# Layer-normed graph propagation, eight steps as a matrix polynomial, with residual

A Trainium2 kernel in raw Bass, and a series of changes to it. Each change is traced through the code, then its result is given.

The kernel builds a node matrix `L` and powers of a feature matrix in `R` once, derives `LT`, `L2T`, `L3T` and the coefficient blocks `C` from them, and keeps operands as hi and lo parts so that three matmuls give one precise product. Samples are then taken in groups of four: each is normalized, passed through ReLU, transposed, and multiplied by `LT`, `L2T` and `C`, and each group is multiplied twice by `L3T`. TensorE writes the PSUM buffers `psW`, `psZ`, `psT` and `psS`; ScalarE writes the hi parts, VectorE the other lo parts and the sums into `xs`, GpSimd `ident`, `L_lo`, `g_terms` and the bias addition. SP and ScalarE issue the loads of the inputs, and SP stores each finished tile. Only the named semaphores order the five instruction streams.

## The inputs

The reference program's inputs, by name, type and shape:

~~~text
x: float32 [16, 512, 128]
adj: float32 [512, 512]
L0_gnn_alpha_train: float32 [512]
L0_gnn_w: float32 [128, 128]
L0_gnn_d: float32 [128]
L0_gnn_fc_in_w: float32 [128, 128]
L0_gnn_fc_in_b: float32 [128]
~~~

## The kernel

This version passes the check below.

~~~python
from contextlib import ExitStack
from math import comb
import concourse.bass as bass
from concourse import mybir
ALU = mybir.AluOpType
ACT = mybir.ActivationFunctionType
AX = mybir.AxisListType
F32 = mybir.dt.float32
F32R = mybir.dt.float32r
P = 128
STEPS = 8
DT = 1.0 / STEPS
EPS = 1e-5
GB = 4
def build(nc, x, adj, alpha, w, d, fc_w, fc_b, out):
    B, N, D = x.shape
    T = N // P
    G = B // GB
    assert D == P and N == T * P and GB * D == 512 and N == 512 and B == G * GB
    place = {3 * (2 - c) + s: (s, c) for s in range(3) for c in range(3)}
    x_dram = x.rearrange("b (p t) d -> b p (t d)", t=T)
    out_dram = out.rearrange("(g b) (p t) d -> g t p b d", b=GB, t=T)
    adj_dram = adj.rearrange("(p t) m -> t p m", t=T)
    with ExitStack() as ctx:
        def sb(name, shape, dt=F32):
            return ctx.enter_context(nc.sbuf_tensor(name, shape, dt))
        def psum(name, shape):
            return ctx.enter_context(nc.psum_tensor(name, shape, F32))
        def sem(name):
            return ctx.enter_context(nc.semaphore(name))
        def pair(name, shape):
            return sb(name + "_hi", shape, F32R), sb(name + "_lo", shape, F32R)
        xs = sb("xs", [P, B, T, D])
        ident = sb("ident", [P, P])
        ones, unused = sb("ones", [P, 1]), sb("unused", [P, 2])
        binom = sb("binom", [P, STEPS + 1])
        adj_sb = sb("adj_sb", [P, T, N])
        alpha_sb = sb("alpha_sb", [P, T])
        exp_alpha = sb("exp_alpha", [P, T])
        gate = sb("gate", [P, T])
        diag = sb("diag", [P, T])
        L = sb("L", [P, T, T, P])
        L_hi, L_lo = pair("L", [P, T, T, P])
        LT_hi, LT_lo = pair("LT", [P, T, N])
        L2T_hi, L2T_lo = pair("L2T", [P, T, N])
        L3T_hi, L3T_lo = pair("L3T", [P, T, N])
        w_sb = sb("w_sb", [P, P])
        d_sb = sb("d_sb", [P, 1])
        d_clip = sb("d_clip", [P, 1])
        wT = sb("wT", [P, P])
        wTd = sb("wTd", [P, P])
        fc_sb = sb("fc_sb", [P, P])
        b_rows = sb("b_rows", [P, P])
        R = sb("R", [P, STEPS + 1, P])
        C = sb("C", [P, 3, 3 * P])
        C_hi, C_lo = pair("C", [P, 3, 3 * P])
        u_col = sb("u_col", [P, T, 3])
        u_split = sb("u_split", [P, T, P], F32R)
        u_rows = sb("u_rows", [P, N])
        g_raw = sb("g_raw", [P, STEPS + 1])
        g_col = sb("g_col", [P, P])
        g_rows = sb("g_rows", [P, P])
        bias = sb("bias", [P, T * D])
        stats = sb("stats", [P, T, 6])
        halves, halves_apart, apart_sq = sb("halves", [P, T, 2]), sb("halves_apart", [P, T]), sb("apart_sq", [P, T])
        mean = sb("mean", [P, T])
        var_eps, std, rstd0, newton, rstd = (sb(n, [P, T]) for n in ("var_eps", "std", "rstd0", "newton", "rstd"))
        normed = [sb(f"normed{n}", [P, T, D]) for n in range(2)]
        x0 = [pair(f"x0_{n}", [P, T, D]) for n in range(2)]
        srcT = [[pair(f"src{s}T_{n}", [P, N]) for s in range(3)] for n in range(2)]
        q2_hi, q2_lo = pair("q2", [P, T, GB, D])
        g_terms = adj_sb[:].rearrange("p t n -> p (t n)")[:, 0:(STEPS + 1) * P].rearrange("p (k n) -> p k n", n=P)
        r1 = adj_sb[:].rearrange("p t (b d) -> p t b d", b=GB)
        y1_sum = [sb(f"y1_sum{n}", [P, GB * D]) for n in range(2)]
        y1_hi, y1_lo = (a[:].rearrange("p t c q -> p t (c q)") for a in (L_hi, L_lo))
        psW = psum("psW", [P, T, 512])
        psZ = psum("psZ", [P, 2, 512])
        psT = psum("psT", [P, 512])
        psS = psum("psS", [P, 512])
        adj_in = [sem(f"adj_in{t}") for t in range(T)]
        alpha_in, w_in, d_in, fc_in, b_in = (sem(n) for n in ("alpha_in", "w_in", "d_in", "fc_in", "b_in"))
        x_in = [sem(f"x_in{j}") for j in range(GB)]
        zeros_set, ident_set, r0_set, binom_set = (sem(n) for n in ("zeros_set", "ident_set", "r0_set", "binom_set"))
        ones_set, u_zero = sem("ones_set"), sem("u_zero")
        exp_set, gate_chain, gate_set = sem("exp_set"), sem("gate_chain"), sem("gate_set")
        L_scaled, L_set, L_hi_set, L_lo_set = sem("L_scaled"), sem("L_set"), sem("L_hi_set"), sem("L_lo_set")
        LT_done, LT_hi_set, LT_lo_set = sem("LT_done"), sem("LT_hi_set"), sem("LT_lo_set")
        L2T_done, L2T_hi_set, L2T_lo_set = sem("L2T_done"), sem("L2T_hi_set"), sem("L2T_lo_set")
        L3T_done, L3T_hi_set, L3T_lo_set = sem("L3T_done"), sem("L3T_hi_set"), sem("L3T_lo_set")
        d_set, wT_done, wTd_set = sem("d_set"), sem("wT_done"), sem("wTd_set")
        R_done, R_set = sem("R_done"), sem("R_set")
        FR_done, FR_set, C_sum, C_hi_set, C_lo_set = sem("FR_done"), sem("FR_set"), sem("C_sum"), sem("C_hi_set"), sem("C_lo_set")
        g_terms_set, g_raw_set, g_set, g_rows_done, g_rows_set = sem("g_terms_set"), sem("g_raw_set"), sem("g_set"), sem("g_rows_done"), sem("g_rows_set")
        u_chain, u_split_set, u_rows_done, u_rows_set = sem("u_chain"), sem("u_split_set"), sem("u_rows_done"), sem("u_rows_set")
        u_cols_done, bias_done, bias_set = sem("u_cols_done"), sem("bias_done"), sem("bias_set")
        ln_chain, std_set, normed_set, x0_hi_set, x0_lo_set = sem("ln_chain"), sem("std_set"), sem("normed_set"), sem("x0_hi_set"), sem("x0_lo_set")
        xT_done, xT_hi_set, xT_lo_set = sem("xT_done"), sem("xT_hi_set"), sem("xT_lo_set")
        z_done, z_hi_set, z_lo_set = sem("z_done"), sem("z_hi_set"), sem("z_lo_set")
        c_done, q2_lo_set, c_hi_set, c_lo_set, bias_added = sem("c_done"), sem("q2_lo_set"), sem("c_hi_set"), sem("c_lo_set"), sem("bias_added")
        y1_done, y1_sum_set, y1_hi_set, y1_lo_set = sem("y1_done"), sem("y1_sum_set"), sem("y1_hi_set"), sem("y1_lo_set")
        y_done, y_set, stored = sem("y_done"), sem("y_set"), sem("stored")
        WARM_UP = 5
        LN = 9
        LN_VAR = 5
        block = ctx.enter_context(nc.Block())
        @block.sync
        def _(sp):
            sp.dma_start(w_sb[:], w).then_inc(w_in, 16)
            sp.dma_start(alpha_sb[:], alpha.rearrange("(p t) -> p t", t=T)).then_inc(alpha_in, 16)
            for t in range(T):
                sp.dma_start(adj_sb[:, t, :], adj_dram[t]).then_inc(adj_in[t], 16)
            for j in range(GB):
                sp.dma_start(xs[:, j, :, :], x_dram[j]).then_inc(x_in[j], 16)
            with sp.Fori(1, G) as g:
                for j in range(GB):
                    sp.wait_ge(x_in[j], 16 * g)
                    sp.dma_start(xs[:, bass.ds(GB * g + j, 1), :, :],
                                 x_dram[bass.ds(GB * g + j, 1)].rearrange("o p n -> (o p) n")).then_inc(x_in[j], 16)
            with sp.Fori(0, G) as g:
                for t in range(T):
                    sp.wait_ge(y_set, T * g + t + 1)
                    sp.dma_start(out_dram[bass.ds(g, 1), t].rearrange("o p b d -> (o p) b d"),
                                 xs[:, bass.ds(GB * g, GB), t, :]).then_inc(stored, 16)
            sp.wait_ge(stored, 16 * G * T)
        @block.gpsimd
        def _(pool):
            nc.gpsimd.memset(ident[:], 0.0).then_inc(zeros_set, 1)
            pool.wait_ge(zeros_set, 1)
            nc.gpsimd.affine_select(out=ident[:], in_=ident[:], compare_op=ALU.not_equal, fill=1.0, base=0,
                                    pattern=[[-1, P]], channel_multiplier=1).then_inc(ident_set, 1)
            pool.wait_ge(ident_set, 1)
            nc.gpsimd.tensor_copy(R[:, STEPS, :], ident[:]).then_inc(r0_set, 1)
            for k in range(STEPS + 1):
                ins = nc.gpsimd.memset(binom[:, k:k + 1], float(comb(STEPS, k)))
            ins.then_inc(binom_set, 1)
            for t in range(T):
                pool.wait_ge(L_hi_set, t + 1)
                nc.gpsimd.tensor_tensor(L_lo[:, t], L[:, t], L_hi[:, t].bitcast(F32), ALU.subtract).then_inc(L_lo_set, 1)
            pool.wait_ge(R_set, 4)
            pool.wait_ge(b_in, 16)
            pool.wait_ge(L_set, T)
            pool.wait_ge(r0_set, 1)
            nc.gpsimd.tensor_tensor(g_terms, R[:], b_rows[:].rearrange("p (o n) -> p o n", o=1)
                                    .to_broadcast([P, STEPS + 1, P]), ALU.mult).then_inc(g_terms_set, 1)
            def group(g):
                for j in range(GB):
                    pool.wait_ge(c_lo_set, 2 * (GB * g + j) + 2)
                    xb = xs[:, bass.ds(GB * g + j, 1), :, :].rearrange("p o t d -> p (o t d)")
                    nc.gpsimd.tensor_tensor(xb, xb, bias[:], ALU.add).then_inc(bias_added, 1)
            pool.wait_ge(bias_set, 1)
            with pool.Fori(0, G) as g:
                group(g)
        @block.scalar
        def _(act):
            act.dma_start(d_sb[:], d.rearrange("(p o) -> p o", o=1)).then_inc(d_in, 16)
            act.wait_ge(ones_set, 1)
            nc.scalar.activation(unused[:, 0:1], ones[:], ACT.Exp)
            act.dma_start(fc_sb[:], fc_w).then_inc(fc_in, 16)
            act.dma_start(b_rows[:], fc_b.partition_broadcast(P)).then_inc(b_in, 16)
            act.wait_ge(alpha_in, 16)
            nc.scalar.activation(exp_alpha[:], alpha_sb[:], ACT.Exp, scale=-1.0).then_inc(exp_set, 1)
            nc.scalar.activation(unused[:, 1:2], ones[:], ACT.Sqrt)
            def power_of_r(n, lo, hi):
                act.wait_ge(R_done, n)
                nc.scalar.activation(R[:, lo:hi, :], psS[:, 0:(hi - lo) * P], ACT.Copy).then_inc(R_set, 1)
            def split_L(t):
                act.wait_ge(L_set, t + 1)
                nc.scalar.activation(L_hi[:, t], L[:, t], ACT.Copy).then_inc(L_hi_set, 1)
            def power_hi(done, count, hi, hi_set, t):
                act.wait_ge(done, count)
                nc.scalar.activation(hi[:, t, :], psW[:, t, :], ACT.Copy).then_inc(hi_set, 1)
            def fr_scaled(n):
                act.wait_ge(FR_done, n + 1)
                for k in range(3 * n, 3 * n + 3):
                    s, c = place[k]
                    ins = nc.scalar.activation(C[:, s, c * P:(c + 1) * P], psS[:, (k - 3 * n) * P:(k - 3 * n + 1) * P],
                                               ACT.Copy, scale=float(comb(STEPS, k)))
                ins.then_inc(FR_set, 1)
            def deviation(i):
                act.wait_ge(ln_chain, LN * i + LN_VAR)
                nc.scalar.activation(std[:], var_eps[:], ACT.Sqrt).then_inc(std_set, 1)
            def x0_hi(i, n):
                act.wait_ge(normed_set, i + 1)
                if not (isinstance(i, int) and i < 2):
                    act.wait_ge(z_done, 2 * i - 2)
                nc.scalar.activation(x0[n][0][:], normed[n][:], ACT.Relu).then_inc(x0_hi_set, 1)
            def xT_hi(i, n):
                act.wait_ge(xT_done, i + 1)
                nc.scalar.activation(srcT[n][0][0][:], psT[:], ACT.Relu).then_inc(xT_hi_set, 1)
            def z_hi(i, n, s):
                act.wait_ge(z_done, 2 * i + s)
                nc.scalar.activation(srcT[n][s][0][:], psZ[:, s - 1, :], ACT.Copy).then_inc(z_hi_set, 1)
            def c_hi(i, j):
                for h in range(2):
                    act.wait_ge(c_done, 2 * i + h + 1)
                    nc.scalar.activation(q2_hi[:, 2 * h:2 * h + 2, j, :], psW[:, 2 * h:2 * h + 2, 0:P], ACT.Copy)
                    nc.scalar.activation(r1[:, 2 * h:2 * h + 2, j, :], psW[:, 2 * h:2 * h + 2, P:2 * P],
                                         ACT.Copy).then_inc(c_hi_set, 1)
            def y1_hi_part(g):
                for t in range(T):
                    act.wait_ge(y1_sum_set, T * g + t + 1)
                    nc.scalar.activation(y1_hi[:, t], y1_sum[t % 2][:], ACT.Copy).then_inc(y1_hi_set, 1)
            def group(g, last=False):
                xT_hi(GB * g + 2, 0)
                z_hi(GB * g + 2, 0, 1)
                z_hi(GB * g + 2, 0, 2)
                c_hi(GB * g + 1, 1)
                xT_hi(GB * g + 3, 1)
                z_hi(GB * g + 3, 1, 1)
                z_hi(GB * g + 3, 1, 2)
                if not last:
                    deviation(GB * g + 4)
                c_hi(GB * g + 2, 2)
                if not last:
                    x0_hi(GB * g + 4, 0)
                    deviation(GB * g + 5)
                c_hi(GB * g + 3, 3)
                if not last:
                    x0_hi(GB * g + 5, 1)
                    deviation(GB * g + 6)
                    xT_hi(GB * g + 4, 0)
                    z_hi(GB * g + 4, 0, 1)
                    z_hi(GB * g + 4, 0, 2)
                    x0_hi(GB * g + 6, 0)
                    deviation(GB * g + 7)
                y1_hi_part(g)
                if not last:
                    xT_hi(GB * g + 5, 1)
                    z_hi(GB * g + 5, 1, 1)
                    z_hi(GB * g + 5, 1, 2)
                    x0_hi(GB * g + 7, 1)
                    c_hi(GB * g + 4, 0)
            power_of_r(1, 7, 8)
            power_of_r(2, 6, 7)
            split_L(0)
            power_of_r(3, 4, 6)
            split_L(1)
            split_L(2)
            power_of_r(4, 0, 4)
            power_hi(LT_done, 1, LT_hi, LT_hi_set, 0)
            power_hi(LT_done, 1, LT_hi, LT_hi_set, 1)
            split_L(3)
            power_hi(LT_done, 1, LT_hi, LT_hi_set, 2)
            power_hi(LT_done, 1, LT_hi, LT_hi_set, 3)
            fr_scaled(0)
            deviation(0)
            power_hi(L2T_done, 1, L2T_hi, L2T_hi_set, 0)
            fr_scaled(1)
            x0_hi(0, 0)
            power_hi(L2T_done, 2, L2T_hi, L2T_hi_set, 1)
            fr_scaled(2)
            deviation(1)
            power_hi(L2T_done, 3, L2T_hi, L2T_hi_set, 2)
            power_hi(L2T_done, 4, L2T_hi, L2T_hi_set, 3)
            x0_hi(1, 1)
            xT_hi(0, 0)
            z_hi(0, 0, 1)
            for t in range(T):
                power_hi(L3T_done, t + 1, L3T_hi, L3T_hi_set, t)
            act.wait_ge(C_sum, STEPS)
            nc.scalar.activation(C_hi[:], C[:], ACT.Copy).then_inc(C_hi_set, 1)
            deviation(2)
            z_hi(0, 0, 2)
            xT_hi(1, 1)
            z_hi(1, 1, 1)
            x0_hi(2, 0)
            z_hi(1, 1, 2)
            deviation(3)
            x0_hi(3, 1)
            c_hi(0, 0)
            with act.Fori(0, G - 1) as g:
                group(g)
            group(G - 1, last=True)
        @block.tensor
        def _(pe):
            def product(o, a, b, start, stop):
                nc.tensor.matmul(o, a[0], b[0], start=start, stop=False)
                nc.tensor.matmul(o, a[0], b[1], start=False, stop=False)
                return nc.tensor.matmul(o, a[1], b[0], start=False, stop=stop)
            def power_tile(b_hi, b_lo, t):
                for k in range(T):
                    ins = product(psW[:, t, :], (L_hi[:, k, t, :], L_lo[:, k, t, :]), (b_hi[:, k, :], b_lo[:, k, :]),
                                  k == 0, k == T - 1)
                return ins
            def transpose_x(i, n):
                pe.wait_ge(normed_set, i + 1)
                if not (isinstance(i, int) and i < 1):
                    pe.wait_ge(xT_lo_set, i)
                for t in range(T):
                    ins = nc.tensor.transpose(psT[:, t * P:(t + 1) * P], normed[n][:, t, :], ident[:])
                ins.then_inc(xT_done, 1)
            def make_z(i, n, s):
                if s == 1:
                    pe.wait_ge(x0_lo_set, i + 1)
                if not (isinstance(i, int) and i < 1):
                    pe.wait_ge(z_lo_set, 2 * i - 2 + s)
                lsT_hi, lsT_lo = (LT_hi, LT_lo) if s == 1 else (L2T_hi, L2T_lo)
                for m in range(T):
                    ins = product(psZ[:, s - 1, :], (x0[n][0][:, m, :], x0[n][1][:, m, :]),
                                  (lsT_hi[:, m, :], lsT_lo[:, m, :]), m == 0, m == T - 1)
                ins.then_inc(z_done, 1)
            def make_c(i, j, n):
                pe.wait_ge(xT_lo_set, i + 1)
                pe.wait_ge(z_lo_set, 2 * i + 2)
                for t in range(T):
                    if t % 2 == 0 and j > 0:
                        pe.wait_ge(c_lo_set, 2 * i - 1 + t // 2)
                    if t % 2 == 0 and j == 0 and not (isinstance(i, int) and i == 0):
                        pe.wait_ge(y_set, i - 2 + t)
                    nodes = slice(t * P, (t + 1) * P)
                    for s in range(3):
                        ins = product(psW[:, t, 0:3 * P], (srcT[n][s][0][:, nodes], srcT[n][s][1][:, nodes]),
                                      (C_hi[:, s, :], C_lo[:, s, :]), s == 0, s == 2)
                    if t % 2 == 1:
                        ins.then_inc(c_done, 1)
            def make_y1(g):
                for t in range(T):
                    if t % 2 == 0:
                        pe.wait_ge(c_lo_set, 2 * GB * g + 2 * GB - 1 + t // 2)
                    nodes = slice(t * P, (t + 1) * P)
                    for m in range(T):
                        if t == 0 and m % 2 == 0:
                            pe.wait_ge(q2_lo_set, 2 * GB * g + 2 * GB - 1 + m // 2)
                        ins = product(psW[:, t, :], (L3T_hi[:, m, nodes], L3T_lo[:, m, nodes]),
                                      (q2_hi[:, m], q2_lo[:, m]), m == 0, m == T - 1)
                    ins.then_inc(y1_done, 1)
            def make_y(g):
                for t in range(T):
                    nodes = slice(t * P, (t + 1) * P)
                    for m in range(T):
                        if t == 0:
                            pe.wait_ge(y1_lo_set, T * g + m + 1)
                        ins = product(psW[:, t, :], (L3T_hi[:, m, nodes], L3T_lo[:, m, nodes]),
                                      (y1_hi[:, m], y1_lo[:, m]), m == 0, m == T - 1)
                    ins.then_inc(y_done, 1)
            def group(g, last=False):
                transpose_x(GB * g + 2, 0)
                make_z(GB * g + 2, 0, 1)
                make_z(GB * g + 2, 0, 2)
                make_c(GB * g + 1, 1, 1)
                transpose_x(GB * g + 3, 1)
                make_z(GB * g + 3, 1, 1)
                make_z(GB * g + 3, 1, 2)
                make_c(GB * g + 2, 2, 0)
                make_c(GB * g + 3, 3, 1)
                if not last:
                    transpose_x(GB * g + 4, 0)
                    make_z(GB * g + 4, 0, 1)
                    make_z(GB * g + 4, 0, 2)
                make_y1(g)
                if not last:
                    transpose_x(GB * g + 5, 1)
                    make_z(GB * g + 5, 1, 1)
                    make_z(GB * g + 5, 1, 2)
                make_y(g)
                if not last:
                    make_c(GB * g + 4, 0, 0)
            def u_times(b_hi, b_lo):
                for n, (b, m) in enumerate([(b, m) for b in (b_hi, b_lo) for m in range(T)]):
                    ins = nc.tensor.matmul(psS[:], u_split[:, m, :], b[:, m, :], start=(n == 0), stop=(n == 2 * T - 1))
                ins.then_inc(u_rows_done, 1)
            def u_columns():
                for t in range(T):
                    ins = nc.tensor.transpose(psS[:, t * P:(t + 1) * P], u_rows[:, t * P:(t + 1) * P], ident[:])
                ins.then_inc(u_cols_done, 1)
            def power_of_r(n, by, lo, hi):
                pe.wait_ge(R_set, n)
                nc.tensor.matmul(psS[:, 0:(hi + 1 - lo) * P], R[:, STEPS - by, :],
                                 R[:, STEPS - hi:STEPS + 1 - lo, :], start=True, stop=True).then_inc(R_done, 1)
            def transpose_l(t):
                pe.wait_ge(L_set, t + 1)
                for m in range(T):
                    ins = nc.tensor.transpose(psW[:, m, t * P:(t + 1) * P], L[:, t, m, :], ident[:])
                if t == T - 1:
                    ins.then_inc(LT_done, 1)
            pe.wait_ge(ident_set, 1)
            for _ in range(WARM_UP):
                nc.tensor.matmul(psZ[:, 0, 0:P], ident[:], ident[:], start=True, stop=True)
            pe.wait_ge(w_in, 16)
            nc.tensor.transpose(psS[:, 0:P], w_sb[:], ident[:]).then_inc(wT_done, 1)
            pe.wait_ge(wTd_set, 1)
            nc.tensor.matmul(psS[:, 0:P], wTd[:], wT[:], start=True, stop=True).then_inc(R_done, 1)
            power_of_r(1, 1, 1, 1)
            transpose_l(0)
            power_of_r(2, 2, 1, 2)
            transpose_l(1)
            transpose_l(2)
            power_of_r(3, 4, 1, 4)
            transpose_l(3)
            def fr_product(n):
                pe.wait_ge(R_set, 4)
                if n:
                    pe.wait_ge(FR_set, n)
                nc.tensor.matmul(psS[:, 0:3 * P], fc_sb[:], R[:, 3 * n:3 * n + 3, :], start=True,
                                 stop=True).then_inc(FR_done, 1)
            pe.wait_ge(fc_in, 16)
            pe.wait_ge(r0_set, 1)
            fr_product(0)
            for k in range(T):
                pe.wait_ge(L_lo_set, k + 1)
                pe.wait_ge(LT_lo_set, k + 1)
                ins = product(psW[:, 0, :], (L_hi[:, k, 0, :], L_lo[:, k, 0, :]), (LT_hi[:, k, :], LT_lo[:, k, :]),
                              k == 0, k == T - 1)
            ins.then_inc(L2T_done, 1)
            fr_product(1)
            power_tile(LT_hi, LT_lo, 1).then_inc(L2T_done, 1)
            fr_product(2)
            power_tile(LT_hi, LT_lo, 2).then_inc(L2T_done, 1)
            power_tile(LT_hi, LT_lo, 3).then_inc(L2T_done, 1)
            transpose_x(0, 0)
            make_z(0, 0, 1)
            pe.wait_ge(L2T_lo_set, T)
            power_tile(L2T_hi, L2T_lo, 0).then_inc(L3T_done, 1)
            pe.wait_ge(FR_set, 3)
            pe.wait_ge(u_split_set, 1)
            u_times(LT_hi, LT_lo)
            power_tile(L2T_hi, L2T_lo, 1).then_inc(L3T_done, 1)
            pe.wait_ge(u_rows_set, 1)
            pe.wait_ge(g_set, 1)
            nc.tensor.transpose(psS[:, 0:P], g_col[:], ident[:]).then_inc(g_rows_done, 1)
            power_tile(L2T_hi, L2T_lo, 2).then_inc(L3T_done, 1)
            pe.wait_ge(g_rows_set, 1)
            u_columns()
            power_tile(L2T_hi, L2T_lo, 3).then_inc(L3T_done, 1)
            pe.wait_ge(u_split_set, 2)
            for t in range(T):
                ins = nc.tensor.transpose(psS[:, t * P:(t + 1) * P], u_split[:, t, :].bitcast(F32), ident[:])
            ins.then_inc(u_rows_done, 1)
            make_z(0, 0, 2)
            pe.wait_ge(u_rows_set, 2)
            pe.wait_ge(L3T_lo_set, T)
            u_times(L3T_hi, L3T_lo)
            transpose_x(1, 1)
            make_z(1, 1, 1)
            pe.wait_ge(u_rows_set, 3)
            u_columns()
            make_z(1, 1, 2)
            pe.wait_ge(u_split_set, 3)
            u_times(L3T_hi, L3T_lo)
            pe.wait_ge(C_lo_set, 1)
            make_c(0, 0, 0)
            pe.wait_ge(u_rows_set, 4)
            for t in range(T):
                ins = nc.tensor.matmul(psS[:, t * P:(t + 1) * P], u_rows[:, t * P:(t + 1) * P], g_rows[:],
                                       start=True, stop=True)
            ins.then_inc(bias_done, 1)
            with pe.Fori(0, G - 1) as g:
                group(g)
            group(G - 1, last=True)
        @block.vector
        def _(dve):
            def lo_part(lo, full, hi):
                return nc.vector.tensor_tensor(lo, full, hi.bitcast(F32), ALU.subtract)
            def power_lo(hi_set, hi, lo, lo_set, t):
                dve.wait_ge(hi_set, t + 1)
                lo_part(lo[:, t, :], psW[:, t, :], hi[:, t, :]).then_inc(lo_set, 1)
            def statistics(i, j, g):
                dve.wait_ge(x_in[j], 16 * g + 16)
                xb = xs[:, bass.ds(i, 1), :, :]
                for t in range(T):
                    ins = nc.vector.bn_stats(stats[:, t, :], xb[:, :, t, :].rearrange("p o d -> p (o d)"))
                ins.then_inc(ln_chain, 1)
                dve.wait_ge(ln_chain, LN * i + 1)
                nc.vector.tensor_tensor(halves[:], stats[:, :, 1:3], stats[:, :, 4:6], ALU.add)
                nc.vector.tensor_tensor(halves_apart[:], stats[:, :, 1], stats[:, :, 4],
                                        ALU.subtract).then_inc(ln_chain, 1)
                dve.wait_ge(ln_chain, LN * i + 2)
                nc.vector.tensor_scalar(mean[:], halves[:, :, 0], 0.5, None, ALU.mult)
                nc.vector.tensor_tensor(apart_sq[:], halves_apart[:], halves_apart[:], ALU.mult).then_inc(ln_chain, 1)
                dve.wait_ge(ln_chain, LN * i + 3)
                nc.vector.scalar_tensor_tensor(apart_sq[:], apart_sq[:], D / 4.0, halves[:, :, 1], ALU.mult,
                                               ALU.add).then_inc(ln_chain, 1)
                dve.wait_ge(ln_chain, LN * i + 4)
                nc.vector.tensor_scalar(var_eps[:], apart_sq[:], 1.0 / D, EPS, ALU.mult, ALU.add).then_inc(ln_chain, 1)
            def normalize(i, n):
                dve.wait_ge(std_set, i + 1)
                nc.vector.reciprocal(rstd0[:], std[:]).then_inc(ln_chain, 1)
                dve.wait_ge(ln_chain, LN * i + 6)
                nc.vector.tensor_tensor(newton[:], var_eps[:], rstd0[:], ALU.mult).then_inc(ln_chain, 1)
                dve.wait_ge(ln_chain, LN * i + 7)
                nc.vector.scalar_tensor_tensor(newton[:], newton[:], -0.5, rstd0[:], ALU.mult, ALU.mult).then_inc(ln_chain, 1)
                dve.wait_ge(ln_chain, LN * i + 8)
                nc.vector.scalar_tensor_tensor(rstd[:], newton[:], 1.5, rstd0[:], ALU.add, ALU.mult).then_inc(ln_chain, 1)
                dve.wait_ge(ln_chain, LN * i + 9)
                xb = xs[:, bass.ds(i, 1), :, :]
                if not (isinstance(i, int) and i < 2):
                    dve.wait_ge(xT_done, i - 1)
                    dve.wait_ge(x0_hi_set, i - 1)
                for t in range(T):
                    ins = nc.vector.tensor_scalar(normed[n][:, t, :], xb[:, :, t, :].rearrange("p o d -> p (o d)"),
                                                  mean[:, t:t + 1], rstd[:, t:t + 1], ALU.subtract, ALU.mult)
                ins.then_inc(normed_set, 1)
            def relu_lo(lo, full, hi):
                return nc.vector.scalar_tensor_tensor(lo, full, 0.0, hi.bitcast(F32), ALU.max, ALU.subtract)
            def x0_lo(i, n):
                dve.wait_ge(x0_hi_set, i + 1)
                relu_lo(x0[n][1][:], normed[n][:], x0[n][0][:]).then_inc(x0_lo_set, 1)
            def xT_lo(i, n):
                dve.wait_ge(xT_hi_set, i + 1)
                relu_lo(srcT[n][0][1][:], psT[:], srcT[n][0][0][:]).then_inc(xT_lo_set, 1)
            def z_lo(i, n, s):
                dve.wait_ge(z_hi_set, 2 * i + s)
                lo_part(srcT[n][s][1][:], psZ[:, s - 1, :], srcT[n][s][0][:]).then_inc(z_lo_set, 1)
            def c_lo(i, j):
                for h in range(2):
                    dve.wait_ge(c_hi_set, 2 * i + h + 1)
                    t2 = slice(2 * h, 2 * h + 2)
                    lo_part(q2_lo[:, t2, j, :], psW[:, t2, 0:P], q2_hi[:, t2, j, :]).then_inc(q2_lo_set, 1)
                    xb = xs[:, bass.ds(i, 1), t2, :].rearrange("p o t d -> p (o t) d")
                    nc.vector.tensor_tensor(xb, psW[:, t2, 2 * P:3 * P], xb, ALU.add).then_inc(c_lo_set, 1)
            def y1_lo_tile(g, t):
                dve.wait_ge(y1_hi_set, T * g + t + 1)
                lo_part(y1_lo[:, t], y1_sum[t % 2][:], y1_hi[:, t]).then_inc(y1_lo_set, 1)
            def y1_part(g):
                for t in range(T):
                    dve.wait_ge(y1_done, T * g + t + 1)
                    if t >= 2:
                        dve.wait_ge(y1_lo_set, T * g + t - 1)
                    nc.vector.tensor_tensor(y1_sum[t % 2][:], psW[:, t, :], r1[:, t].rearrange("p b d -> p (b d)"),
                                            ALU.add).then_inc(y1_sum_set, 1)
                    if t:
                        y1_lo_tile(g, t - 1)
                y1_lo_tile(g, T - 1)
            def y_part(g):
                dve.wait_ge(bias_added, GB * g + GB)
                for t in range(T):
                    dve.wait_ge(y_done, T * g + t + 1)
                    xg = xs[:, bass.ds(GB * g, GB), t, :]
                    nc.vector.tensor_tensor(xg, psW[:, t, :].rearrange("p (b d) -> p b d", b=GB), xg,
                                            ALU.add).then_inc(y_set, 1)
            def group(g, last=False):
                xT_lo(GB * g + 2, 0)
                z_lo(GB * g + 2, 0, 1)
                z_lo(GB * g + 2, 0, 2)
                c_lo(GB * g + 1, 1)
                xT_lo(GB * g + 3, 1)
                z_lo(GB * g + 3, 1, 1)
                z_lo(GB * g + 3, 1, 2)
                if not last:
                    statistics(GB * g + 4, 0, g + 1)
                c_lo(GB * g + 2, 2)
                if not last:
                    normalize(GB * g + 4, 0)
                    statistics(GB * g + 5, 1, g + 1)
                    x0_lo(GB * g + 4, 0)
                c_lo(GB * g + 3, 3)
                if not last:
                    normalize(GB * g + 5, 1)
                    statistics(GB * g + 6, 2, g + 1)
                    x0_lo(GB * g + 5, 1)
                    xT_lo(GB * g + 4, 0)
                    z_lo(GB * g + 4, 0, 1)
                    z_lo(GB * g + 4, 0, 2)
                    normalize(GB * g + 6, 0)
                    statistics(GB * g + 7, 3, g + 1)
                    x0_lo(GB * g + 6, 0)
                y1_part(g)
                if not last:
                    xT_lo(GB * g + 5, 1)
                    z_lo(GB * g + 5, 1, 1)
                    z_lo(GB * g + 5, 1, 2)
                    normalize(GB * g + 7, 1)
                    x0_lo(GB * g + 7, 1)
                y_part(g)
                if not last:
                    c_lo(GB * g + 4, 0)
            def split_u(n, block_u):
                dve.wait_ge(u_chain, n)
                o = 32 * block_u
                nc.vector.tensor_copy(u_split[:, :, o:o + 3], u_col[:]).then_inc(u_chain, 1)
                dve.wait_ge(u_chain, n + 1)
                lo_part(u_split[:, :, o + 3:o + 6], u_col[:], u_split[:, :, o:o + 3]).then_inc(u_split_set, 1)
            def add_u_columns(n, lo, hi, first):
                dve.wait_ge(u_chain, n)
                columns = psS[:].rearrange("p (t c) -> p t c", c=P)[:, :, 32 + first:32 + first + 3 + hi - lo]
                nc.vector.tensor_copy(u_col[:, :, lo:hi], columns[:, :, 0:hi - lo]).then_inc(u_chain, 1)
                dve.wait_ge(u_chain, n + 1)
                nc.vector.tensor_tensor(u_col[:, :, lo:hi], columns[:, :, 3:3 + hi - lo], u_col[:, :, lo:hi],
                                        ALU.add).then_inc(u_chain, 1)
            def keep_u_rows(done, block_to, block_from):
                dve.wait_ge(u_rows_done, done)
                to, fr = 32 * block_to, 32 * block_from
                nc.vector.tensor_copy(u_rows[to:to + 6, :], psS[fr:fr + 6, :]).then_inc(u_rows_set, 1)
            def make_l(t):
                dve.wait_ge(adj_in[t], 16)
                nc.vector.tensor_scalar(L[:, t], adj_sb[:, t, :].rearrange("p (q c) -> p c q", c=T), gate[:, t:t + 1],
                                        None, ALU.mult).then_inc(L_scaled, 1)
                dve.wait_ge(L_scaled, t + 1)
                nc.vector.scalar_tensor_tensor(L[:, t, t, :], ident[:], diag[:, t:t + 1], L[:, t, t, :], ALU.mult,
                                               ALU.add).then_inc(L_set, 1)
            def polynomial(i):
                if i:
                    dve.wait_ge(C_sum, i)
                for k in range(STEPS - i):
                    s, c = place[k]
                    block_k = C[:, s, c * P:(c + 1) * P]
                    ins = nc.vector.scalar_tensor_tensor(block_k, R[:, STEPS - i, :], DT * comb(k + i, k), block_k,
                                                         ALU.mult, ALU.add)
                ins.then_inc(C_sum, 1)
            nc.vector.memset(ones[:], 1.0).then_inc(ones_set, 1)
            nc.vector.memset(u_split[:].bitcast(F32), 0.0).then_inc(u_zero, 1)
            nc.vector.memset(u_rows[:], 0.0).then_inc(u_zero, 1)
            nc.vector.memset(g_col[:], 0.0).then_inc(u_zero, 1)
            nc.vector.memset(u_col[:], 1.0).then_inc(u_chain, 1)
            dve.wait_ge(d_in, 16)
            nc.vector.tensor_scalar(d_clip[:], d_sb[:], 0.0, 1.0, ALU.max, ALU.min).then_inc(d_set, 1)
            dve.wait_ge(wT_done, 1)
            nc.vector.tensor_copy(wT[:], psS[:, 0:P])
            dve.wait_ge(d_set, 1)
            nc.vector.tensor_scalar(wTd[:], psS[:, 0:P], d_clip[:, 0:1], DT, ALU.mult, ALU.mult).then_inc(wTd_set, 1)
            dve.wait_ge(exp_set, 1)
            nc.vector.tensor_scalar(exp_alpha[:], exp_alpha[:], 1.0, None, ALU.add).then_inc(gate_chain, 1)
            dve.wait_ge(gate_chain, 1)
            nc.vector.reciprocal(gate[:], exp_alpha[:]).then_inc(gate_chain, 1)
            dve.wait_ge(gate_chain, 2)
            nc.vector.tensor_scalar(gate[:], gate[:], DT * 0.5, None, ALU.mult).then_inc(gate_chain, 1)
            dve.wait_ge(gate_chain, 3)
            nc.vector.tensor_scalar(diag[:], gate[:], -1.0, 1.0 - DT, ALU.mult, ALU.add).then_inc(gate_set, 1)
            dve.wait_ge(gate_set, 1)
            dve.wait_ge(ident_set, 1)
            for t in range(T):
                make_l(t)
            statistics(0, 0, 0)
            for t in range(T):
                power_lo(LT_hi_set, LT_hi, LT_lo, LT_lo_set, t)
            normalize(0, 0)
            statistics(1, 1, 0)
            x0_lo(0, 0)
            dve.wait_ge(u_chain, 1)
            nc.vector.tensor_reduce(u_col[:, :, 1], L[:].rearrange("p t c q -> p t (c q)"), AX.X,
                                    ALU.add).then_inc(u_chain, 1)
            dve.wait_ge(u_zero, 3)
            split_u(2, 1)
            power_lo(L2T_hi_set, L2T_hi, L2T_lo, L2T_lo_set, 0)
            power_lo(L2T_hi_set, L2T_hi, L2T_lo, L2T_lo_set, 1)
            normalize(1, 1)
            statistics(2, 2, 0)
            power_lo(L2T_hi_set, L2T_hi, L2T_lo, L2T_lo_set, 2)
            power_lo(L2T_hi_set, L2T_hi, L2T_lo, L2T_lo_set, 3)
            x0_lo(1, 1)
            dve.wait_ge(FR_set, 3)
            dve.wait_ge(r0_set, 1)
            polynomial(0)
            polynomial(1)
            dve.wait_ge(g_terms_set, 1)
            nc.vector.tensor_reduce(g_raw[:], g_terms, AX.X, ALU.add).then_inc(g_raw_set, 1)
            dve.wait_ge(g_raw_set, 1)
            dve.wait_ge(binom_set, 1)
            blocks = g_col[:, 0:3 * 32].rearrange("p (n c) -> p n c", c=32)
            for o in (0, 3):
                ins = nc.vector.tensor_tensor(blocks[:, :, o:o + 3], g_raw[:].rearrange("p (n c) -> p n c", c=3),
                                              binom[:].rearrange("p (n c) -> p n c", c=3), ALU.mult)
            ins.then_inc(g_set, 1)
            xT_lo(0, 0)
            z_lo(0, 0, 1)
            polynomial(2)
            power_lo(L3T_hi_set, L3T_hi, L3T_lo, L3T_lo_set, 0)
            keep_u_rows(1, 1, 1)
            polynomial(3)
            power_lo(L3T_hi_set, L3T_hi, L3T_lo, L3T_lo_set, 1)
            dve.wait_ge(g_rows_done, 1)
            nc.vector.tensor_copy(g_rows[:], psS[:, 0:P]).then_inc(g_rows_set, 1)
            polynomial(4)
            power_lo(L3T_hi_set, L3T_hi, L3T_lo, L3T_lo_set, 2)
            dve.wait_ge(u_cols_done, 1)
            add_u_columns(3, 2, 3, 1)
            split_u(5, 1)
            for i in range(5, STEPS):
                polynomial(i)
            power_lo(L3T_hi_set, L3T_hi, L3T_lo, L3T_lo_set, 3)
            keep_u_rows(2, 0, 1)
            dve.wait_ge(C_hi_set, 1)
            lo_part(C_lo[:], C[:], C_hi[:]).then_inc(C_lo_set, 1)
            z_lo(0, 0, 2)
            keep_u_rows(3, 1, 1)
            xT_lo(1, 1)
            z_lo(1, 1, 1)
            dve.wait_ge(u_cols_done, 2)
            add_u_columns(6, 0, 3, 0)
            split_u(8, 2)
            normalize(2, 0)
            statistics(3, 3, 0)
            z_lo(1, 1, 2)
            x0_lo(2, 0)
            keep_u_rows(4, 2, 2)
            normalize(3, 1)
            x0_lo(3, 1)
            c_lo(0, 0)
            dve.wait_ge(bias_done, 1)
            nc.vector.tensor_copy(bias[:], psS[:]).then_inc(bias_set, 1)
            with dve.Fori(0, G - 1) as g:
                group(g)
            group(G - 1, last=True)
_INS = ["x", "adj", "L0_gnn_alpha_train", "L0_gnn_w", "L0_gnn_d", "L0_gnn_fc_in_w", "L0_gnn_fc_in_b"]
def kernel(**inputs):
    import numpy as np
    import concourse.bacc as bacc
    from concourse.bass_utils import run_bass_kernel_spmd
    nc = bacc.Bacc("TRN2", target_bir_lowering=False, num_devices=1)
    arrays, args = {}, []
    for name in _INS:
        a = np.ascontiguousarray(inputs[name])
        arrays[f"in_{name}"] = a
        args.append(nc.dram_tensor(f"in_{name}", a.shape, mybir.dt.from_np(a.dtype), kind="ExternalInput").ap())
    args.append(nc.dram_tensor("out_0", arrays["in_x"].shape, F32, kind="ExternalOutput").ap())
    build(nc, *args)
    r = run_bass_kernel_spmd(nc, [arrays], core_ids=[0])
    return r.results[0]["out_0"]
~~~

## The check

Each version is built for the chip and then run in the instruction-level simulator with its race detector on. The run must end, and the outputs must be finite and agree with the reference within bounds. A version can fail by a data race (a PSUM bank conflict among them), a semaphore race, a deadlock, NaN or inf, wrong values, a read of memory that it has not written, or a refusal by the build. The simulator fills memory that was never written with NaN and refuses most reads of bytes that still belong to an earlier tile.

## Change 1, to the kernel above

~~~diff
--- before.py
+++ after.py
@@ -305,8 +305,6 @@
                 for t in range(T):
                     if t % 2 == 0 and j > 0:
                         pe.wait_ge(c_lo_set, 2 * i - 1 + t // 2)
-                    if t % 2 == 0 and j == 0 and not (isinstance(i, int) and i == 0):
-                        pe.wait_ge(y_set, i - 2 + t)
                     nodes = slice(t * P, (t + 1) * P)
                     for s in range(3):
                         ins = product(psW[:, t, 0:3 * P], (srcT[n][s][0][:, nodes], srcT[n][s][1][:, nodes]),
@@ -315,12 +313,10 @@
                         ins.then_inc(c_done, 1)
             def make_y1(g):
                 for t in range(T):
-                    if t % 2 == 0:
-                        pe.wait_ge(c_lo_set, 2 * GB * g + 2 * GB - 1 + t // 2)
                     nodes = slice(t * P, (t + 1) * P)
                     for m in range(T):
                         if t == 0 and m % 2 == 0:
-                            pe.wait_ge(q2_lo_set, 2 * GB * g + 2 * GB - 1 + m // 2)
+                            pe.wait_ge(c_lo_set, 2 * GB * g + 2 * GB - 1 + m // 2)
                         ins = product(psW[:, t, :], (L3T_hi[:, m, nodes], L3T_lo[:, m, nodes]),
                                       (q2_hi[:, m], q2_lo[:, m]), m == 0, m == T - 1)
                     ins.then_inc(y1_done, 1)
@@ -354,6 +350,7 @@
                     make_z(GB * g + 5, 1, 2)
                 make_y(g)
                 if not last:
+                    pe.wait_ge(y_set, T * g + T)
                     make_c(GB * g + 4, 0, 0)
             def u_times(b_hi, b_lo):
                 for n, (b, m) in enumerate([(b, m) for b in (b_hi, b_lo) for m in range(T)]):
~~~

The change replaces the `y_set` waits inside `make_c` with one wait before its call in `group`, and makes `make_y1` wait on `c_lo_set` in its first tile only, no longer on `q2_lo_set`. Two things are to be checked: whether those `c_lo_set` counts cover the `q2_lo` writes and every `psW` bank `make_y1` overwrites, and whether `y_set` at `T * g + T` covers all `y_part` reads of `psW`.

In `c_lo`, each half h first writes `q2_lo` and then adds the third block of `psW` into `xs`, raising `c_lo_set`. VectorE's queue is strict FIFO and an attached increment fires on completion, as the PSUM page of the Trainium skill states, so count 2i + h + 1 of `c_lo_set` covers the `q2_lo` write ahead of it. For sample 4g + 3 the counts are 8g + 7 for h = 0 (tiles 0 and 1) and 8g + 8 for h = 1 (tiles 2 and 3). `make_y1` waits for 8g + 7 at m = 0 and 8g + 8 at m = 2, before it reads those `q2_lo` tiles. Banks 0 and 1 of `psW` are free at 8g + 7; banks 2 and 3 are written only in later t, after 8g + 8. ScalarE's reads are counted by `c_hi_set`, which `c_lo` awaits.

`y_part` raises `y_set` once per tile, so `T * g + T` counts all four reads of group g. `y_part` itself waits only for `y_done` from `make_y`, already issued, and `bias_added`, which follows `c_lo_set` at 8g + 8. On VectorE `y_part` precedes `c_lo(4g + 4, 0)`, so no circle forms.

Verdict: it passes the check.

Result: the version passed the check.

## Change 2, to the kernel above

~~~diff
--- before.py
+++ after.py
@@ -602,12 +602,6 @@
             nc.vector.memset(u_rows[:], 0.0).then_inc(u_zero, 1)
             nc.vector.memset(g_col[:], 0.0).then_inc(u_zero, 1)
             nc.vector.memset(u_col[:], 1.0).then_inc(u_chain, 1)
-            dve.wait_ge(d_in, 16)
-            nc.vector.tensor_scalar(d_clip[:], d_sb[:], 0.0, 1.0, ALU.max, ALU.min).then_inc(d_set, 1)
-            dve.wait_ge(wT_done, 1)
-            nc.vector.tensor_copy(wT[:], psS[:, 0:P])
-            dve.wait_ge(d_set, 1)
-            nc.vector.tensor_scalar(wTd[:], psS[:, 0:P], d_clip[:, 0:1], DT, ALU.mult, ALU.mult).then_inc(wTd_set, 1)
             dve.wait_ge(exp_set, 1)
             nc.vector.tensor_scalar(exp_alpha[:], exp_alpha[:], 1.0, None, ALU.add).then_inc(gate_chain, 1)
             dve.wait_ge(gate_chain, 1)
@@ -618,7 +612,14 @@
             nc.vector.tensor_scalar(diag[:], gate[:], -1.0, 1.0 - DT, ALU.mult, ALU.add).then_inc(gate_set, 1)
             dve.wait_ge(gate_set, 1)
             dve.wait_ge(ident_set, 1)
-            for t in range(T):
+            make_l(0)
+            dve.wait_ge(d_in, 16)
+            nc.vector.tensor_scalar(d_clip[:], d_sb[:], 0.0, 1.0, ALU.max, ALU.min).then_inc(d_set, 1)
+            dve.wait_ge(wT_done, 1)
+            nc.vector.tensor_copy(wT[:], psS[:, 0:P])
+            dve.wait_ge(d_set, 1)
+            nc.vector.tensor_scalar(wTd[:], psS[:, 0:P], d_clip[:, 0:1], DT, ALU.mult, ALU.mult).then_inc(wTd_set, 1)
+            for t in range(1, T):
                 make_l(t)
             statistics(0, 0, 0)
             for t in range(T):
~~~

The change moves the VectorE instructions that produce `d_clip`, `wT` and `wTd` from before the gate computation to between `make_l(0)` and the remaining `make_l` calls. Two things are to be checked: whether everything VectorE waits for up to and including `make_l(0)` can arrive without `wTd_set`, and whether `psS[:, 0:P]` keeps the transposed `w_sb` until both `wT` and `wTd` have been computed from it.

Up to and including `make_l(0)`, VectorE waits for `exp_set`, its own `gate_chain`, `gate_set` and `L_scaled`, and for `ident_set` and `adj_in[0]`. `exp_set` needs `ones_set`, raised by the first VectorE memset, and `alpha_in`; on ScalarE the first wait on TensorE, `R_done` at 1, comes after it. `ident_set` needs only GpSimd's `zeros_set`, and `adj_in[0]` is a load. All of these arrive while TensorE stands at `pe.wait_ge(wTd_set, 1)`. The moved part then waits for `d_in` and for `wT_done`, which needs `ident_set` and `w_in`. `L_scaled` and `L_set` still count tiles 0 to 3 in order.

TensorE writes the transposed `w_sb` to `psS[:, 0:P]` and raises `wT_done`. Its next write there, the matmul of `wTd[:]` and `wT[:]`, stands behind `wTd_set` at 1. That increment sits on the `wTd` instruction, and the copy to `wT` is ahead of it in VectorE's strict FIFO. Both reads are therefore finished before the overwrite, and both operands are written. ScalarE first reads `psS` after `R_done`.

Verdict: it passes the check.

Result: the version passed the check.

## Change 3, to the kernel above

~~~diff
--- before.py
+++ after.py
@@ -105,9 +105,12 @@
         block = ctx.enter_context(nc.Block())
         @block.sync
         def _(sp):
+            sp.dma_start(alpha_sb[:], alpha.rearrange("(p t) -> p t", t=T)).then_inc(alpha_in, 16)
+            sp.dma_start(adj_sb[:, 0, :], adj_dram[0]).then_inc(adj_in[0], 16)
             sp.dma_start(w_sb[:], w).then_inc(w_in, 16)
-            sp.dma_start(alpha_sb[:], alpha.rearrange("(p t) -> p t", t=T)).then_inc(alpha_in, 16)
-            for t in range(T):
+            sp.dma_start(adj_sb[:, 1, :], adj_dram[1]).then_inc(adj_in[1], 16)
+            sp.dma_start(d_sb[:], d.rearrange("(p o) -> p o", o=1)).then_inc(d_in, 16)
+            for t in range(2, T):
                 sp.dma_start(adj_sb[:, t, :], adj_dram[t]).then_inc(adj_in[t], 16)
             for j in range(GB):
                 sp.dma_start(xs[:, j, :, :], x_dram[j]).then_inc(x_in[j], 16)
@@ -139,7 +142,6 @@
             pool.wait_ge(R_set, 4)
             pool.wait_ge(b_in, 16)
             pool.wait_ge(L_set, T)
-            pool.wait_ge(r0_set, 1)
             nc.gpsimd.tensor_tensor(g_terms, R[:], b_rows[:].rearrange("p (o n) -> p o n", o=1)
                                     .to_broadcast([P, STEPS + 1, P]), ALU.mult).then_inc(g_terms_set, 1)
             def group(g):
~~~

The change reorders the first loads on the SP queue, adds a load of `d_sb` there that increments `d_in`, and drops the GpSimd wait on `r0_set`. Two things are to be checked: whether `d_in` at 16 means that every write to `d_sb` has landed before `d_clip` is computed, and whether the copy into `R[:, STEPS, :]` is still ordered before the `g_terms` multiply.

Two loads now write `d_sb`: the first instruction of the ScalarE stream, `act.dma_start(d_sb[:], ...)`, and the new one on SP, behind the loads of `alpha_sb`, `adj_sb[:, 0, :]`, `w_sb` and `adj_sb[:, 1, :]`. Each adds 16 to `d_in`, so the total is 32, while VectorE passes `dve.wait_ge(d_in, 16)`. ScalarE's load alone can supply that 16; `d_clip` then reads `d_sb`, and SP's load, which waits for nothing, writes `d_sb` afterwards with no order against that read. The late bytes are equal, but the chip is not safe either: the DMA page of the Trainium skill has each of 16 engines add 1, so increments from both loads can make 16 before every partition has landed.

The `g_terms` multiply reads `R[:, STEPS, :]` with waits on `R_set`, `b_in` and `L_set`, none of which carries GpSimd's own `r0_set`, so that read is unordered as well. It is met later: `R_set` at 4 needs the products of `wTd`, and `wTd` needs `d_clip`.

Verdict: it fails with a data race.

Result: the version failed with a data race.

~~~text
RaceCondition: Single-core race (core 0)
WRITE(d_sb) without proper synchronization with prior op READ(d_sb) which is DVE instruction #6, but this WRITE is only synchronized with DVE instructions through #0. The current op is SDMA packets on HWDGE queue of SP (qSPDynamicHW) engines 0,1,2,3,4,5,6,7,8,9,10,11,12,13,14,15 (#4 on engine 0).
Prior Instruction I-1641 : DVE TensorScalarPtr wait:S[d_in]>=16 out=[dt.float32@d_clip_set:[[1, 128], [1, 1]]] in=[dt.float32@d_sb_set:[[1, 128], [1, 1]], 0, 1] op0=AluOpType.max reverse0=False op1=AluOpType.min reverse1=False apply_transpose=False is_tensor_scalar_addr=False is_scalar_tensor_tensor=False is_tensor_tensor_scan=False negate_second_output=False  update:S[d_set]++1
[cut]
~~~
